# A change to a kernel

A Trainium2 kernel in raw Bass. Each change is traced through the code before it is run; then its result is given, and at the end why.

## The inputs

From the reference program:

~~~python
kernel_name = 'mk_vit_tower_d1_tok_img768_r4_dad0ba'
~~~

The reference program's inputs, by name, type and shape:

~~~text
x: float32 [16, 128, 192, 1]
L0_tok_dw_w: float32 [192, 1, 7, 1]
L0_tok_pw_w: float32 [192, 192]
L0_tok_pw_b: float32 [192]
L0_tok_ln_g: float32 [192]
L0_tok_ln_b: float32 [192]
L0_attn_W_attn: float32 [192, 576]
L0_attn_b_attn: float32 [576]
L0_attn_W_proj: float32 [192, 192]
L0_attn_b_proj: float32 [192]
L0_ffn_Wr: float32 [192, 8]
L0_ffn_w1: float32 [8, 192, 768]
L0_ffn_w3: float32 [8, 192, 768]
L0_ffn_w2: float32 [8, 768, 192]
L0_ffn_s1: float32 [192, 768]
L0_ffn_s3: float32 [192, 768]
L0_ffn_s2: float32 [768, 192]
~~~

## The kernel

This version passes the check below. Parts that the changes do not touch are left out, as marked.

~~~python
from contextlib import ExitStack
import concourse.bass as bass
from concourse import mybir
ALU = mybir.AluOpType
ACT = mybir.ActivationFunctionType
AX = mybir.AxisListType
F32 = mybir.dt.float32
F32R = mybir.dt.float32r
BF16 = mybir.dt.bfloat16
I32 = mybir.dt.int32
RADD = bass.bass_isa.ReduceOp.add
NB, L, D = 16, 128, 192
N = NB * L
DC = 96
DA, DB = 128, D - 128
DW = D + DB
HI_A, HI_LO_B, LO_A = range(3)
TAPS = 7
NH, HS = 12, 16
HG = 3
NG = NH // HG
NE, INNER = 8, 768
IC = INNER // 128
RW = DW + NE + 1
CAP = (N * 2 * 5 // 4) // NE
CT = CAP // 128
HALF = CAP // 2
GT = 4
GN = GT * L
NEG = -1.0e30
ACTIVE = range(-4, NB + 2)
FIRST, LAST = 2, 11
BITS = 30
class Tile:
    def __init__(self, const, reg=None):
        self.const, self.reg = const, reg
    def __add__(self, k):
        return Tile(self.const + k, self.reg)
    @property
    def v(self):
        return self.const if self.reg is None else self.reg * 2 + self.const
    @property
    def pair(self):
        return self.const // 2 if self.reg is None else self.reg + self.const // 2
    @property
    def parity(self):
        return self.const % 2
    def inside(self):
        return self.reg is not None or 0 <= self.const < NB
    def after(self, k):
        return self.reg is not None or self.const >= k
def vit_tower(nc, xT, dw, pwT, pw_b, ln_g, ln_b, wqkv, b_attn, wproj, b_proj, wr, w13, w2,
              s13, s2, out):
    with ExitStack() as ctx:
        def sb(name, shape, dt=F32, scope=ctx):
            return scope.enter_context(nc.sbuf_tensor(name, shape, dt))
        def ps(name, shape, dt=F32):
            return ctx.enter_context(nc.psum_tensor(name, shape, dt))
        def sem(name):
            return ctx.enter_context(nc.semaphore(name))
        slots_in = nc.dram_tensor("slots_in", [NE * CAP + 2 * N, RW], F32).ap()
        acc = nc.dram_tensor("acc", [1 + N + 2 * CAP, D], F32).ap()
# ... lines 63 to 67 left out
        H = sb("H", [128, NB, D])
        xn2 = sb("xn2", [128, NB, RW])
        xs = sb("xs", [128, 3, N], F32R)
        edesc = sb("edesc", [128, NB, NE])
        ebase = sb("ebase", [128, NB, NE])
        dump = sb("dump", [128, 2, NB])
        rt = sb("rt", [128, 8, NB, NE])
        RT = [rt[:, i] for i in range(8)]
        RS = [sb(f"rs{i}", [128, NB]) for i in range(4)]
        score = sb("score", [128, NB, NE])
        oh = sb("oh", [128, 2, NB, NE])
        wgt = sb("wgt", [128, 2, NB])
        thr = sb("thr", [128, NE], I32)
        digit = sb("digit", [128, 3, NE], I32)
        cand = sb("cand", [128, 3, NE], I32)
        above = rt[:, 3:6]
        cnt = sb("cnt", [128, 3, NE])
        tot = sb("tot", [128, 3, NE])
        ge = sb("ge", [128, 3, NE], I32)
        dst_i = sb("dst_i", [128, 2, NB], I32)
        spare = sb("spare", [128, 2, CT])
        unused = sb("unused", [128, CT])
        wslot = sb("wslot", [128, 2, CT])
        row_i = sb("row_i", [128, 2, CT], I32)
        segm = sb("segm", [128, NE, NB])
        raw_a = sb("raw_a", [128, 2, INNER])
        raw_b = sb("raw_b", [128, 2, INNER])
        raw_2 = sb("raw_2", [128, IC, D])
        wa = sb("wa", [128, 2, 2, 2, INNER], F32R)
        wb_hi = sb("wb_hi", [128, 2, 2, INNER], F32R)
        wb_lo = sb("wb_lo", [DB, 2, 2, INNER], F32R)
        w2s = sb("w2s", [128, 2, IC, 2, D], F32R)
        ctx_a = ExitStack()
        def sa(name, shape, dt=F32):
            return sb(name, shape, dt, ctx_a)
        xb = sa("xb", [DC, 2, 2, L + TAPS - 1])
        dw_sb = sa("dw_sb", [DC, 2, TAPS])
# ... lines 105 to 140 left out
        sg, gf = sgf[:, 0], sgf[:, 1]
        lgT = sgf[0:NE].rearrange("p a b n -> p (a b n)")
        G = sb("G", [128, 2, IC, CAP], F32R)
# ... lines 144 to 192 left out
        s_hi = sem("s_hi")
# ... lines 194 to 201 left out
        s_rt = sem("s_rt")
        s_rex = sem("s_rex")
        s_thr = sem("s_thr")
        s_cnt = sem("s_cnt")
        s_tot = sem("s_tot")
# ... lines 207 to 212 left out
        s_silu = sem("s_silu")
        s_mul = sem("s_mul")
        s_d = sem("s_d")
        s_ye = sem("s_ye")
        s_xt = sem("s_xt")
        s_xte = sem("s_xte")
        s_xhi = sem("s_xhi")
        s_add = [sem("s_add0"), sem("s_add1")]
        s_info = sem("s_info")
        s_sh = sem("s_sh")
        s_y1 = sem("s_y1")
        s_unused = sem("s_unused")
        s_wt = sem("s_wt")
        s_base = sem("s_base")
        s_out = sem("s_out")
        N_ZERO = -(-NE * CAP * RW // 128 // (2 * CT * D))
        N_WA = 6
        FREE = 2
        ADDED = 16 * CT
        SH = NB // GT
        POOL_LO = 2
        HI_AT = 3
        PIECES = 11
        EARLY = 3
        U_E0, D_E0 = SH * IC, SH * GT
        def search_at(grp, chunk=None, tile=None):
            if grp == 0:
                return tile is not None or chunk >= 2
            return grp == 1 and (chunk is not None or tile == 0)
        def steps(eng, body):
            for i in ACTIVE:
                if i < FIRST or i > LAST:
                    body(Tile(i))
                elif i == FIRST:
                    with eng.Fori(0, (LAST - FIRST + 1) // 2) as r:
                        body(Tile(FIRST, r))
                        body(Tile(FIRST + 1, r))
        block = ctx.enter_context(nc.Block())
        @block.sync
        def _(sp):
            def load_x(b):
                if b.after(2):
                    sp.wait_ge(s_conv, b.v * 14 - 14)
                sp.dma_start(xb[:, b.parity, :, :], xT[:, :, bass.ds(b.v, 1), :].rearrange(
                    "p c o n -> p c (o n)")).then_inc(s_x[b.parity], 16)
            load_x(Tile(0))
            sp.dma_start(dw_sb[:], dw).then_inc(s_wa, 16)
# ... lines 260 to 269 left out
            for half in (wr_raw[0:DB, 1], wr_raw[DB:128, 1]):
                sp.dma_start(half, wr[DA:D]).then_inc(s_sw, 16)
            def load_w(gate_up, w_down, hi=None, low=None):
                if low is not None:
                    sp.wait_ge(s_hiw, hi)
                    sp.wait_ge(s_low, low(4))
                sp.dma_start(raw_a[:], gate_up[0:DA]).then_inc(s_raw[0], 16)
                if low is not None:
                    sp.wait_ge(s_low, low(8))
                sp.dma_start(raw_b[0:DB], gate_up[DA:D]).then_inc(s_raw[1], 16)
                sp.dma_start(raw_b[DB:128], gate_up[DA:D]).then_inc(s_raw[1], 16)
                if low is not None:
                    sp.wait_ge(s_low, low(PIECES))
                sp.dma_start(raw_2[:], w_down).then_inc(s_raw[2], 16)
# ... lines 284 to 286 left out
            def load_expert(e):
                load_w(w13[bass.ds(e.v, 1)].rearrange("o p w n -> p (o w) n"),
                       w2[bass.ds(e.v, 1)].rearrange("o p c n -> p (o c) n"),
                       e.v * 3 + 3, lambda n: e.v * PIECES + n)
# ... lines 291 to 300 left out
            for grp in range(SH):
                sp.wait_ge(s_ye, GT * (grp + 1) + FREE)
                sp.dma_start(acc[1 + grp * GN:1 + (grp + 1) * GN, :].rearrange("(t p) d -> p t d", p=128),
                             H[:, grp * GT:(grp + 1) * GT, :]).then_inc(s_base, 16)
            def load_xg(e):
                sp.dma_start(xg[:, e.parity], slots_in[bass.ds(e.v * CAP, CAP), :].rearrange(
                    "(t p) d -> p t d", p=128)).then_inc(s_xg[e.parity], 16)
# ... lines 308 to 310 left out
            def expert(e):
                sp.wait_ge(s_xt, e.v * CT + CT)
                sp.wait_ge(s_info, e.v * 3 + 3)
                load_xg(e + 2)
                load_expert(e + 2)
# ... lines 316 to 323 left out
        def _(pool):
# ... lines 325 to 358 left out
            g.iota(dump[:], pattern=[[N, 2], [L, NB]], base=NE * CAP, channel_multiplier=1,
                   allow_small_or_imprecise_dtypes=True).then_inc(s_cst, 1)
            pool.wait_ge(s_bc, 16 * 3)
            def rsqrt(n, eps, done, b, stats):
                pool.wait_ge(s_l3 if n == 2 else s_ln, stats)
                g.tensor_tensor(ve[:, n], mv[:, n, 1:2], eps[:], ALU.add).then_inc(done, 1)
                pool.wait_ge(done, b.v * 2 + 1)
                g.tensor_tensor(rstd[:, n], ve[:, n], mhalf[:], ALU.pow).then_inc(done, 1)
            def split_lo(job, par, n):
                m, k = (n // 4, n % 4) if n < 8 else (2, n - 8)
                half, cols = k // 2, slice(k % 2 * (INNER // 2), (k % 2 + 1) * (INNER // 2))
                if m == 0:
                    lo, raw, hi = wa[:, par, 1, half, cols], raw_a[:, half, cols], wa[:, par, 0, half, cols]
                elif m == 1:
                    lo, raw, hi = wb_lo[:, par, half, cols], raw_b[0:DB, half, cols], wb_hi[0:DB, par, half, cols]
                else:
                    pair = slice(2 * k, 2 * k + 2)
                    lo, raw, hi = w2s[:, par, pair, 1], raw_2[:, pair], w2s[:, par, pair, 0]
                pool.wait_ge(s_hiw, job * 3 + (m + 1))
                g.tensor_tensor(lo, raw, hi.bitcast(F32), ALU.subtract).then_inc(s_low, 1)
            def g_lo(u, par, c, c0, n):
                pool.wait_ge(s_hi, u + 1)
                g.tensor_tensor(G[:, 1, c, c0:c0 + n], gf[:, par, 0:n], G[:, 0, c, c0:c0 + n].bitcast(F32),
                                ALU.subtract).then_inc(s_lo, 1)
            def norm(b, k):
                pool.wait_ge(s_rinv, b.v * NG + (k + 1))
                g.tensor_tensor(probs[:, k], probs[:, k],
                                rinv[:, HG * k:HG * (k + 1)].unsqueeze(2).to_broadcast([128, HG, L]),
                                ALU.mult).then_inc(s_norm, 1)
            def step(i):
# ... lines 389 to 398 left out
                if n.inside():
                    rsqrt(1, eps2, s_r2, n, n.v * 7 + 6)
                    pool.wait_ge(s_relu, n.v + 1)
                    g.tensor_tensor(H[:, bass.ds(n.v, 1)].rearrange("p o d -> p (o d)"), h1[:], bproj_bc[:],
                                    ALU.add).then_inc(s_h1b, 1)
                m = i + -1
                if m.inside():
                    rsqrt(2, eps2, s_r3, m, m.v * 5 + 3)
                if i.reg is None and i.const == 0:
                    for n in range(PIECES):
                        split_lo(0, 0, n)
            steps(pool, step)
            pool.wait_ge(s_zf, 1)
            for p in range(2):
                pool.dma_start(acc[1 + N + p * CAP:1 + N + (p + 1) * CAP, :].rearrange("(t p) d -> p t d", p=128),
                               ys[:, p]).then_inc(s_add[p], 16)
            done = 0
            def all_sums():
                nonlocal done
                done += 1
                pool.wait_ge(s_cnt, done)
                g.partition_all_reduce(tot[:].rearrange("p k e -> p (k e)"), cnt[:].rearrange("p k e -> p (k e)"),
                                       128, RADD).then_inc(s_tot, 1)
            for grp in range(POOL_LO):
                for c in range(IC):
                    if search_at(grp, chunk=c):
                        all_sums()
                    g_lo(grp * IC + c, c % 2, c, 0, GN)
                    if grp * IC + c < PIECES:
                        split_lo(1, 1, grp * IC + c)
                for t in range(GT):
                    if search_at(grp, tile=t):
                        all_sums()
            all_sums()
            pool.wait_ge(s_zero, 16 * N_ZERO)
            pool.wait_ge(s_hc, NB)
            pool.wait_ge(s_wt, 1)
            for j in range(2):
                pool.wait_ge(s_ix, j + 1)
                for t in range(NB):
                    pool.indirect_dma_start(slots_in, bass.IndirectOffsetOnAxis(ap=dst_i[:, j, t:t + 1], axis=0),
                                            xn2[:, t, :], None).then_inc(s_scat, 16)
            def rows_ready(e, t):
                if t == 0:
                    before = e.pair if e.parity == 0 else e.pair + 1
                    pool.wait_ge(s_add[1 - e.parity], before * ADDED + 16)
                pool.wait_ge(s_ye, e.v * CT + (D_E0 + t + 1 + FREE))
            def add_rows(e, t):
                pool.indirect_dma_start(acc, bass.IndirectOffsetOnAxis(ap=row_i[:, e.parity, t:t + 1], axis=0),
                                        ys[:, e.parity, t, :], None, compute_op=ALU.add,
                                        ).then_inc(s_add[e.parity], 16)
            def expert(e, more):
                for c in range(IC):
                    g_lo(e.v * (2 * IC) + (U_E0 + IC + c), c % 2, c, HALF, HALF)
                    if 1 <= c <= EARLY and more:
                        split_lo(e.v + 2, e.parity, c - 1)
                if more:
                    for n in range(EARLY, PIECES - CT):
                        split_lo(e.v + 2, e.parity, n)
                for t in range(CT):
                    rows_ready(e, t)
                    if more:
                        split_lo(e.v + 2, e.parity, PIECES - CT + t)
                    add_rows(e, t)
            pool.wait_ge(s_base, 16 * SH)
            with pool.Fori(0, NE // 2 - 1) as r:
                expert(Tile(0, r), True)
                expert(Tile(1, r), True)
            expert(Tile(NE - 2), True)
            expert(Tile(NE - 1), False)
        @block.scalar
        def _(act):
            s = nc.scalar
            def exp(b, k):
                act.wait_ge(s_max, b.v * NG + (k + 1))
                if b.after(1):
                    act.wait_ge(s_ptm, b.v * NG + (k + 1 - NG))
                for h in range(HG):
                    c = HG * k + h
                    last = s.activation(probs[:, k, h], bank_s[k][:, h * L:(h + 1) * L], ACT.Exp,
                                        bias=nmax[:, c:c + 1], accum_out=rsum[:, c:c + 1])
                last.then_inc(s_exp, 1)
            def evac_qv(b):
                act.wait_ge(s_qvm, b.v + 1)
                if b.after(1):
                    act.wait_ge(s_s, b.v * NG)
                s.activation(qT[:].rearrange("p c n -> p (c n)"), bank_qv[0:DC, 0:2 * L], ACT.Copy,
                             scale=float(HS) ** -0.5).then_inc(s_qv, 1)
                if b.after(2):
                    act.wait_ge(s_pv, b.v - 1)
                s.activation(vs[:, b.parity, :, 0:HS], bank_qv[:, 2 * L:2 * L + D].rearrange(
                    "p (h d) -> p h d", h=NH), ACT.Copy).then_inc(s_qv, 1)
            def relu(b):
                act.wait_ge(s_ln, b.v * 7 + 4)
                if b.after(1):
                    act.wait_ge(s_h1b, b.v)
                s.activation(h1[:], un[:], ACT.Relu).then_inc(s_relu, 1)
            def evac_pt(b, k):
                act.wait_ge(s_ptm, b.v * NG + (k + 1))
                if b.after(1):
                    act.wait_ge(s_pv, b.v)
                s.activation(pT[:, HG * k:HG * (k + 1)].rearrange("p h n -> p (h n)"),
                             bank_s[k][:, 0:HG * L], ACT.Copy).then_inc(s_pt, 1)
            def evac_o(b):
                act.wait_ge(s_pv, b.v + 1)
                if b.after(1):
                    act.wait_ge(s_proj, b.v)
                s.activation(oT[:].rearrange("p h n -> p (h n)"), bank_o[:, 0:HG * L], ACT.Copy).then_inc(s_o, 1)
            def evac_t2(b):
                act.wait_ge(s_t2, b.v + 1)
                s.activation(xs[:, HI_A:HI_LO_B + 1, bass.ds(b.v * L, L)],
                             bank_k[:, 0:2 * L].rearrange("p (c n) -> p c n", c=2), ACT.Copy).then_inc(s_xn2t, 1)
            def copy_rows(b):
                act.wait_ge(s_l3, b.v * 5 + 5)
                s.activation(H[:, bass.ds(b.v, 1)].rearrange("p o d -> p (o d)"), hrow[:], ACT.Copy)
                s.activation(xn2[:, bass.ds(b.v, 1), 0:DW].rearrange("p o d -> p (o d)"), xn2s[:], ACT.Copy).then_inc(s_hc, 1)
            def evac_t1(b):
                act.wait_ge(s_t1, b.v + 1)
                if b.after(1):
                    act.wait_ge(s_qvm, b.v)
                s.activation(xnT[0:DC].rearrange("p c n -> p (c n)"), bank_qv[0:DC, 0:2 * L],
                             ACT.Copy).then_inc(s_xnt, 1)
            def step(i):
                if i.inside():
# ... lines 523 to 538 left out
                if (i + -1).inside():
                    copy_rows(i + -1)
                if i.reg is None and i.const == 0:
                    split_hi(0)
            def split_hi(job, par=0, n=None):
                for k, (hi, raw) in enumerate(((wa[:, par, 0], raw_a[:]), (wb_hi[:, par], raw_b[:]),
                                               (w2s[:, par, :, 0], raw_2[:]))):
                    if n is None or k == n:
                        loads = 32 if k == 1 else 16
                        act.wait_ge(s_raw[k], job * loads + loads)
                        s.activation(hi, raw, ACT.Copy).then_inc(s_hiw, 1)
            act.wait_ge(s_cd, 4)
            steps(act, step)
            for k in range(N // 512):
                act.wait_ge(s_lg, k + 1)
                s.activation(lgT[:, 512 * k:512 * (k + 1)], up_a[k % 2][0:NE, 0:512], ACT.Copy).then_inc(s_lgc, 1)
            act.wait_ge(s_rt, 2)
            s.activation(RT[1][:], RT[1][:], ACT.Exp).then_inc(s_rex, 1)
            def silu(u, u_par, n):
                act.wait_ge(s_u, u + 1)
                act.wait_ge(s_mul, u + 1)
                s.activation(sg[:, u_par, 0:n], up_a[u_par][:, 0:n], ACT.Silu).then_inc(s_silu, 1)
            for c in range(IC):
                silu(c, c % 2, GN)
                if 1 <= c < 4:
                    split_hi(1, 1, c - 1)
            with act.Fori(1, SH) as grp:
                for c in range(IC):
                    silu(grp * IC + c, c % 2, GN)
            def expert(e, more):
                for hf in range(2):
                    for c in range(IC):
                        silu(e.v * (2 * IC) + (U_E0 + hf * IC + c), c % 2, HALF)
                        if hf == 0 and c == 3 and more:
                            act.wait_ge(s_d, e.v * CT + D_E0)
                        if HI_AT <= hf * IC + c < HI_AT + 3 and more:
                            split_hi(e.v + 2, e.parity, hf * IC + c - HI_AT)
                for t in range(CT):
                    if t == 0:
                        act.wait_ge(s_add[e.parity], e.pair * ADDED + 16)
                        act.wait_ge(s_info, e.v * 3 + 3)
                    act.wait_ge(s_d, e.v * CT + (D_E0 + t + 1))
                    s.activation(ys[:, e.parity, t, :], down[(e.const * CT + t) % 2][:, 0:D],
                                 ACT.Copy, scale=wslot[:, e.parity, t:t + 1]).then_inc(s_y1, 1)
            act.wait_ge(s_zero, 16 * N_ZERO)
            for p in range(2):
                act.wait_ge(s_add[p], 16)
            with act.Fori(0, NE // 2 - 1) as r:
                expert(Tile(0, r), True)
                expert(Tile(1, r), True)
            expert(Tile(NE - 2), True)
            expert(Tile(NE - 1), False)
        @block.tensor
        def _(pe):
            mm = nc.tensor.matmul
            def rows(c):
                return slice(0, DC + c)
            def pointwise(b):
                pe.wait_ge(s_conv, b.v * 14 + 14)
                if b.after(1):
                    pe.wait_ge(s_ln, b.v * 7 - 4)
                for c in range(2):
                    last = mm(bank_y[:, 0:D], cv[rows(c), b.parity, c], pw_sb[rows(c), c], start=c == 0, stop=c == 1)
                last.then_inc(s_y, 1)
            def turn_xn(b):
                pe.wait_ge(s_ln, b.v * 7 + 7)
                if b.after(1):
                    pe.wait_ge(s_qv, b.v * 2)
                for c in range(2):
                    last = nc.tensor.transpose(bank_qv[0:DC, c * L:(c + 1) * L], xn[:, c * DC:(c + 1) * DC], ident[:])
                last.then_inc(s_t1, 1)
# ... lines 610 to 628 left out
            def scores(b, banks):
# ... lines 630 to 632 left out
                for k in banks:
# ... lines 634 to 638 left out
                    mm(bank_s[k][:, 0:HG * L], identb[:], causal[:].rearrange("p h n -> p (h n)"),
                       start=False, stop=True).then_inc(s_s, 1)
            def turn_p(b):
                for k in range(NG):
                    pe.wait_ge(s_norm, b.v * NG + (k + 1))
                    for h in range(HG):
                        last = nc.tensor.transpose(bank_s[k][:, h * L:(h + 1) * L], probs[:, k, h], ident[:])
                    last.then_inc(s_ptm, 1)
            def pv(b):
                pe.wait_ge(s_qv, b.v * 2 + 2)
                pe.wait_ge(s_pt, b.v * NG + NG)
                if b.after(1):
                    pe.wait_ge(s_l3, b.v * 5 - 4)
                for h in range(NH):
                    j, q = h // 4, h % 4
                    last = mm(bank_o[32 * q:32 * q + 32, j * L:(j + 1) * L], vs[:, b.parity, h], pT[:, h],
                              start=True, stop=True)
                last.then_inc(s_pv, 1)
            def project(b):
                pe.wait_ge(s_o, b.v + 1)
                for j in range(HG):
                    last = mm(bank_o[:, 0:D], oT[:, j], wproj_sb[:, j], start=j == 0, stop=j == HG - 1)
                last.then_inc(s_proj, 1)
            def turn_xn2(b):
                pe.wait_ge(s_l3, b.v * 5 + 5)
                if b.reg is not None or b.const + 2 < NB:
                    pe.wait_ge(s_kbd, b.v * 2 + 6)
                if b.after(1):
                    pe.wait_ge(s_xlo, b.v * 2)
                for c in range(2):
                    last = nc.tensor.transpose(bank_k[:, c * L:(c + 1) * L], xn2s[:, c * DA:(c + 1) * DA], ident[:])
                last.then_inc(s_t2, 1)
# ... lines 671 to 693 left out
            def split_product(bank, w, x):
                hi_a, lo_a, hi_b, lo_b = w
                mm(bank, hi_a, x(HI_A), start=True, stop=False)
                mm(bank, hi_a, x(LO_A), start=False, stop=False)
                mm(bank, lo_a, x(HI_A), start=False, stop=False)
                mm(bank, hi_b, x(HI_LO_B), start=False, stop=False)
                return mm(bank, lo_b, x(HI_LO_B, DB), start=False, stop=True)
            def tokens(c0):
                return lambda part, rows=128: xs[0:rows, part, bass.ds(c0, GN)]
            pe.wait_ge(s_wrs, 5)
            pe.wait_ge(s_xlo, 2 * NB)
            for k in range(N // GN):
                if k >= 2:
                    pe.wait_ge(s_lgc, k - 1)
                split_product(up_a[k % 2][:, 0:GN], (wr_sp[:, 0], wr_sp[:, 2], wr_sp[:, 1], wr_sp[0:DB, 3]),
                              tokens(GN * k)).then_inc(s_lg, 1)
            pe.wait_ge(s_lgc, N // 512)
            for t in range(NB):
                last = nc.tensor.transpose(turn[0][:, t * NE:(t + 1) * NE], lgT[:, t * L:(t + 1) * L], ident[0:NE, 0:NE])
            last.then_inc(s_lgt, 1)
            def up(u, par, w, c, x, n):
                cs = slice(c * 128, (c + 1) * 128)
                pe.wait_ge(s_mul, u + 1)
                for k, bank in enumerate((up_a, up_b)):
                    last = split_product(bank[par][:, 0:n], (wa[:, w, 0, k, cs], wa[:, w, 1, k, cs],
                                                             wb_hi[:, w, k, cs], wb_lo[:, w, k, cs]), x)
                last.then_inc(s_u, 1)
            def down_tile(d, par, u_done, c0, w):
                pe.wait_ge(s_lo, u_done + FREE)
                pe.wait_ge(s_ye, d + 1)
                for c in range(IC):
                    hi, lo = G[:, 0, c, c0:c0 + 128], G[:, 1, c, c0:c0 + 128]
                    mm(down[par][:, 0:2 * D], hi, w2s[:, w, c].rearrange("p h d -> p (h d)"), start=c == 0,
                       stop=False)
                    last = mm(down[par][:, 0:D], lo, w2s[:, w, c, 0], start=False, stop=c == IC - 1)
                last.then_inc(s_d, 1)
            def ranks(n):
                pe.wait_ge(s_pre, 2 * n + 1)
                m = RT[4 + n]
                mm(turn[1][:, 0:NB * NE], tri[:], m[:].rearrange("p t e -> p (t e)"), start=True, stop=True)
                mm(turn[1][:, 128:128 + NB * NE], ones[:], m[:].rearrange("p t e -> p (t e)"),
                   start=True, stop=True).then_inc(s_lgt, 1)
            def shared(grp, counts=False):
                for c in range(IC):
                    up(grp * IC + c, c % 2, 0, c, tokens(grp * GN), GN)
                    if counts and c % 2 == 0 and c < 4:
                        ranks(c // 2)
                for t in range(GT):
                    down_tile(grp * GT + t, t % 2, grp * IC + IC, t * 128, 0)
            pe.wait_ge(s_low, PIECES)
            with pe.Fori(0, POOL_LO) as grp:
                shared(grp)
            for grp in range(POOL_LO, SH):
                shared(grp, grp == POOL_LO)
            def turn_slots(e, t):
                if t == 0:
                    pe.wait_ge(s_xg[e.parity], e.pair * 16 + 16)
                if e.reg is not None or e.const * CT + t >= 2:
                    pe.wait_ge(s_xte, e.v * CT + (t - 1))
                for c in range(2):
                    last = nc.tensor.transpose(turn[(e.const * CT + t) % 2][:, c * 128:(c + 1) * 128],
                                               xg[:, e.parity, t, c * DA:(c + 1) * DA], ident[:])
                last.then_inc(s_xt, 1)
            def expert(e, more):
                p, w = e.parity, (e + 1).parity
                pe.wait_ge(s_low, e.v * PIECES + (PIECES + 8))
                pe.wait_ge(s_xte, e.v * CT + CT)
                for hf in range(2):
                    for c in range(IC):
                        up(e.v * (2 * IC) + (U_E0 + hf * IC + c), c % 2, w, c,
                           lambda part, rows=128: xgs[0:rows, p, part, hf * HALF:(hf + 1) * HALF], HALF)
                        if hf == 1 and c < CT and more:
                            turn_slots(e + 1, c)
                pe.wait_ge(s_low, e.v * PIECES + 2 * PIECES)
                for t in range(CT):
                    u_done = U_E0 + (IC if (t + 1) * 128 <= HALF else 2 * IC)
                    down_tile(e.v * CT + (D_E0 + t), (e.const * CT + t) % 2, e.v * (2 * IC) + u_done, t * 128, w)
            for t in range(CT):
                turn_slots(Tile(0), t)
            with pe.Fori(0, NE // 2 - 1) as r:
                expert(Tile(0, r), True)
                expert(Tile(1, r), True)
            expert(Tile(NE - 2), True)
            expert(Tile(NE - 1), False)
        @block.vector
        def _(dve):
# ... lines 780 to 783 left out
            v.memset(wr_sp[:].bitcast(F32), 0.0).then_inc(s_wrs, 1)
            v.memset(thr[:], 0).then_inc(s_cd, 1)
            for k in range(3):
                v.memset(digit[:, k], (k + 1) << (BITS - 2)).then_inc(s_cd, 1)
            dve.wait_ge(s_cst, 1)
            dve.wait_ge(s_wa, 16 * N_WA)
# ... lines 790 to 792 left out
            def conv(b, part):
# ... lines 794 to 798 left out
                for k in taps:
                    for c in range(2):
                        acc, src = cv[0:DC, b.parity, c], xb[:, b.parity, c, k:k + L]
                        if k == 0:
                            v.tensor_scalar(acc, src, dw_sb[:, c, k:k + 1], None, ALU.mult).then_inc(s_conv, 1)
                        else:
                            dve.wait_ge(s_conv, b.v * 14 + (2 * k + c - 1))
                            v.scalar_tensor_tensor(acc, src, dw_sb[:, c, k:k + 1], acc, ALU.mult,
                                                   ALU.add).then_inc(s_conv, 1)
            def maxima(b, k):
                dve.wait_ge(s_s, b.v * NG + (k + 1))
                v.tensor_reduce(nmax[:, HG * k:HG * (k + 1)], bank_s[k][:, 0:HG * L].rearrange(
                    "p (h n) -> p h n", h=HG), AX.X, ALU.max, negate=True).then_inc(s_max, 1)
            def inverse(b, k):
                dve.wait_ge(s_exp, b.v * NG + (k + 1))
                if b.after(1):
                    dve.wait_ge(s_norm, b.v * NG + (k + 1 - NG))
                v.reciprocal(rinv[:, HG * k:HG * (k + 1)], rsum[:, HG * k:HG * (k + 1)]).then_inc(s_rinv, 1)
            def keys(b, m):
                if m == 0:
                    dve.wait_ge(s_k, b.v + 1)
                    if b.after(1):
                        dve.wait_ge(s_s, b.v * NG)
                v.tensor_tensor(kbd[:, m], bank_k[0:DC, m * L:(m + 1) * L].unsqueeze(1).to_broadcast([DC, 6, L]),
                                headmask[:].unsqueeze(2).to_broadcast([DC, 6, L]), ALU.mult).then_inc(s_kbd, 1)
            def ln1_stats(b):
                dve.wait_ge(s_y, b.v + 1)
                v.bn_stats(st[:, 0], bank_y[:, 0:D]).then_inc(s_ln, 1)
                dve.wait_ge(s_ln, b.v * 7 + 1)
                if b.after(1):
                    dve.wait_ge(s_r1, b.v * 2)
                v.memset(carry[:, 0:1], 0.0)
                v.bn_aggr(mv[:, 0], st[:, 0]).then_inc(s_ln, 1)
                dve.wait_ge(s_ln, b.v * 7 + 2)
            def ln1_apply(b):
                v.scalar_tensor_tensor(tn[:], bank_y[:, 0:D], mv[:, 0, 0:1], g_bc[:], ALU.subtract,
                                       ALU.mult).then_inc(s_ln, 1)
                dve.wait_ge(s_ln, b.v * 7 + 3)
                dve.wait_ge(s_r1, b.v * 2 + 2)
                if b.after(1):
                    dve.wait_ge(s_relu, b.v)
                v.scalar_tensor_tensor(un[:], tn[:], rstd[:, 0], b_bc[:], ALU.mult, ALU.add).then_inc(s_ln, 1)
            def ln2_stats(b):
                dve.wait_ge(s_relu, b.v + 1)
                v.bn_stats(st[:, 1], h1[:]).then_inc(s_ln, 1)
                dve.wait_ge(s_ln, b.v * 7 + 5)
                if b.after(1):
                    dve.wait_ge(s_r2, b.v * 2)
                v.memset(carry[:, 1:2], 0.0)
                v.bn_aggr(mv[:, 1], st[:, 1]).then_inc(s_ln, 1)
                dve.wait_ge(s_ln, b.v * 7 + 6)
            def ln2_apply(b):
                dve.wait_ge(s_r2, b.v * 2 + 2)
                if b.after(1):
                    dve.wait_ge(s_t1, b.v)
                v.tensor_scalar(xn[:], h1[:], mv[:, 1, 0:1], rstd[:, 1], ALU.subtract, ALU.mult).then_inc(s_ln, 1)
            def split_wr():
                dve.wait_ge(s_sw, 48)
                dve.wait_ge(s_wrs, 1)
                v.tensor_copy(wr_sp[:, 0:2, 0:NE], wr_raw[:]).then_inc(s_wrs, 2)
                dve.wait_ge(s_wrs, 3)
                v.tensor_tensor(wr_sp[:, 2:4, 0:NE], wr_raw[:], wr_sp[:, 0:2, 0:NE].bitcast(F32),
                                ALU.subtract).then_inc(s_wrs, 2)
            def lo_rows(b):
                cols = bass.ds(b.v * L, L)
                dve.wait_ge(s_xn2t, b.v + 1)
                v.tensor_tensor(xs[:, LO_A, cols], bank_k[:, 0:L], xs[:, HI_A, cols].bitcast(F32),
                                ALU.subtract).then_inc(s_xlo, 1)
                v.tensor_tensor(xs[DB:128, HI_LO_B, cols], bank_k[DB:128, L:2 * L],
                                xs[DB:128, HI_LO_B, cols].bitcast(F32), ALU.subtract).then_inc(s_xlo, 1)
            def ln3(b):
# ... lines 870 to 872 left out
                if b.after(1):
                    dve.wait_ge(s_hc, b.v)
                v.tensor_tensor(hrow[:], bank_o[:, 0:D], row, ALU.add).then_inc(s_l3, 1)
                dve.wait_ge(s_l3, b.v * 5 + 1)
                v.bn_stats(st[:, 2], hrow[:]).then_inc(s_l3, 1)
# ... lines 878 to 880 left out
            def ln3_apply(b):
                dve.wait_ge(s_l3, b.v * 5 + 3)
                dve.wait_ge(s_r3, b.v * 2 + 2)
                if b.after(1):
                    dve.wait_ge(s_t2, b.v)
                for cols, src in ((slice(0, D), slice(0, D)), (slice(D, DW), slice(DA, D))):
                    v.tensor_scalar(xn2s[:, cols], hrow[:, src], mv[:, 2, 0:1], rstd[:, 2], ALU.subtract,
                                    ALU.mult).then_inc(s_l3, 1)
            def taps(x, parts):
                if x.inside():
                    for part in parts:
                        conv(x, part)
# ... lines 893 to 934 left out
            def link(ins, k=1):
                chain[0] += 1
                ins.then_inc(s_rt, 1)
                dve.wait_ge(s_rt, chain[0])
            def wide(ap):
                return ap.unsqueeze(2).to_broadcast([128, NB, NE])
            def softmax():
                dve.wait_ge(s_lgt, 1)
                lg = turn[0][:, 0:NB * NE].rearrange("p (t e) -> p t e", e=NE)
                link(v.tensor_reduce(RS[0][:], lg, AX.X, ALU.max))
                link(v.tensor_tensor(RT[1][:], lg, wide(RS[0][:]), ALU.subtract))
                dve.wait_ge(s_rex, 1)
                link(v.tensor_reduce(RS[1][:], RT[1][:], AX.X, ALU.add))
                link(v.reciprocal(RS[2][:], RS[1][:]))
                link(v.tensor_tensor(RT[0][:], RT[1][:], wide(RS[2][:]), ALU.mult))
            def best(j):
                link(v.tensor_reduce(RS[j][:], RT[0][:], AX.X, ALU.max))
                link(v.tensor_tensor(RT[1][:], RT[0][:], wide(RS[j][:]), ALU.is_equal))
                link(v.tensor_tensor(RT[1][:], RT[1][:], edesc[:], ALU.mult))
                link(v.tensor_reduce(RS[2][:], RT[1][:], AX.X, ALU.max))
                link(v.tensor_tensor(oh[:, j], edesc[:], wide(RS[2][:]), ALU.is_equal))
            def first_choice():
                best(0)
                link(v.scalar_tensor_tensor(RT[0][:].rearrange("p t e -> p (t e)"),
                                            oh[:, 0].rearrange("p t e -> p (t e)"), -2.0,
                                            RT[0][:].rearrange("p t e -> p (t e)"), ALU.mult, ALU.add))
            def second_choice():
                best(1)
                link(v.tensor_tensor(RS[2][:], RS[0][:], RS[1][:], ALU.add))
                link(v.tensor_scalar(RS[2][:], RS[2][:], 1e-9, None, ALU.max))
                link(v.reciprocal(RS[3][:], RS[2][:]))
                for j in range(2):
                    link(v.tensor_tensor(wgt[:, j], RS[j][:], RS[3][:], ALU.mult))
                    link(v.tensor_tensor(RT[1 + j][:], oh[:, j], wide(wgt[:, j]), ALU.mult))
                link(v.tensor_tensor(RT[3][:], oh[:, 0], oh[:, 1], ALU.add))
                link(v.tensor_tensor(RT[1][:], RT[1][:], RT[2][:], ALU.add))
                link(v.scalar_tensor_tensor(score[:].rearrange("p t e -> p (t e)"),
                                            RT[3][:].rearrange("p t e -> p (t e)"), 1.0,
                                            RT[1][:].rearrange("p t e -> p (t e)"), ALU.subtract, ALU.add))
                v.tensor_copy(xn2[:, :, DW:DW + NE], RT[1][:]).then_inc(s_wt, 1)
            def over(ap):
                return ap.unsqueeze(1).to_broadcast([128, NB, NE])
            def search_count():
                k = len(searched)
                searched.append(k)
                w = 8 * k
                v.tensor_tensor(cand[:], thr[:].unsqueeze(1).to_broadcast([128, 3, NE]), digit[:],
                                ALU.bitwise_or).then_inc(s_thr, 1)
                dve.wait_ge(s_thr, w + 1)
                v.tensor_tensor(above[:], score[:].unsqueeze(1).to_broadcast([128, 3, NB, NE]),
                                cand[:].bitcast(F32).unsqueeze(2).to_broadcast([128, 3, NB, NE]),
                                ALU.is_ge).then_inc(s_thr, 1)
                v.tensor_scalar(digit[:], digit[:], 2, None, ALU.logical_shift_right).then_inc(s_thr, 1)
                dve.wait_ge(s_thr, w + 3)
                v.tensor_reduce(cnt[:], above[:].rearrange("p k t e -> p k e t"), AX.X, ALU.add).then_inc(s_cnt, 1)
            def search_take():
                k = len(searched) - 1
                w = 8 * k
                dve.wait_ge(s_tot, k + 1)
                v.tensor_scalar(ge[:], tot[:], float(CAP), None, ALU.is_ge).then_inc(s_thr, 1)
                for m in range(3):
                    dve.wait_ge(s_thr, w + 4 + m)
                    v.copy_predicated(thr[:], ge[:, m], cand[:, m]).then_inc(s_thr, 1 if m < 2 else 2)
                dve.wait_ge(s_thr, w + 8)
            searched = []
            def gated(u, par, c, c0, n, lo=False):
                dve.wait_ge(s_silu, u + 1)
                dve.wait_ge(s_lo, u + 1)
                v.tensor_tensor(gf[:, par, 0:n], sg[:, par, 0:n], up_b[par][:, 0:n], ALU.mult).then_inc(s_mul, 1)
                dve.wait_ge(s_mul, u + (FREE + 1))
                v.tensor_copy(G[:, 0, c, c0:c0 + n], gf[:, par, 0:n]).then_inc(s_hi, 1)
                if lo:
                    dve.wait_ge(s_hi, u + 1)
                    dve.wait_ge(s_lo, u + FREE)
                    v.tensor_tensor(G[:, 1, c, c0:c0 + n], gf[:, par, 0:n], G[:, 0, c, c0:c0 + n].bitcast(F32),
                                    ALU.subtract).then_inc(s_lo, 1)
            def add_shared(d, par, tile):
                dve.wait_ge(s_d, d + 1)
                row = H[:, tile]
                v.tensor_tensor(row, down[par][:, 0:D], row, ALU.add).then_inc(s_sh, 1)
                dve.wait_ge(s_sh, d + 1)
                v.tensor_tensor(row, down[par][:, D:2 * D], row, ALU.add).then_inc(s_ye, 1)
            def masks():
                t = thr[:].bitcast(F32)
                link(v.tensor_tensor(RT[3][:], score[:], over(t), ALU.is_gt))
                link(v.tensor_reduce(cnt[:, 0], RT[3][:].rearrange("p t e -> p e t"), AX.X, ALU.add))
                v.sem_inc(s_cnt, 1)
                v.tensor_tensor(RT[4][:], score[:], over(t), ALU.is_equal).then_inc(s_pre, 1)
            def ranks(n, mask, res):
# ... lines 1024 to 1029 left out
                sc = RT[7][:].rearrange("p t e -> p (t e)")
                link(v.tensor_tensor_scan(sc, segm[:].rearrange(flat), tr.rearrange(flat), 0.0, ALU.mult, ALU.add))
                link(v.tensor_tensor(sc, sc, tr.rearrange(flat), ALU.subtract))
                link(v.tensor_tensor(res, turn[1][:, 0:NB * NE].rearrange("p (t e) -> p t e", e=NE),
                                     sc.rearrange("p (e t) -> p t e", e=NE), ALU.add))
            def keep():
                ranks(0, RT[4], RT[1][:])
                dve.wait_ge(s_tot, BITS // 2 + 1)
                link(v.tensor_tensor(RT[1][:], RT[1][:], over(tot[:, 0]), ALU.add))
                link(v.tensor_scalar(RT[1][:], RT[1][:], float(CAP), None, ALU.is_lt))
                link(v.tensor_tensor(RT[1][:], RT[1][:], RT[4][:], ALU.mult))
                link(v.tensor_tensor(RT[5][:], RT[1][:], RT[3][:], ALU.add))
                v.sem_inc(s_pre, 2)
            def slots():
                ranks(1, RT[5], RT[1][:])
                link(v.tensor_tensor(RT[1][:], RT[1][:], ebase[:], ALU.add))
            def place(j):
                link(v.tensor_tensor(RT[2][:], oh[:, j], RT[1][:], ALU.mult))
                link(v.tensor_reduce(RS[0][:], RT[2][:], AX.X, ALU.add))
                link(v.tensor_tensor(RT[2][:], oh[:, j], RT[5][:], ALU.mult))
                link(v.tensor_reduce(RS[1][:], RT[2][:], AX.X, ALU.add))
                link(v.tensor_tensor(RS[0][:], RS[0][:], dump[:, j], ALU.subtract))
                link(v.tensor_tensor(RS[0][:], RS[0][:], RS[1][:], ALU.mult))
                link(v.tensor_tensor(dst_i[:, j], RS[0][:], dump[:, j], ALU.add))
                v.sem_inc(s_ix, 1)
            softmax()
            for grp in range(POOL_LO):
                for c in range(IC):
                    search = search_at(grp, chunk=c)
                    if search:
                        search_count()
                    gated(grp * IC + c, c % 2, c, 0, GN)
                    if search:
                        search_take()
                    if grp == 0 and c < 2:
                        (first_choice, second_choice)[c]()
                for t in range(GT):
                    add_shared(grp * GT + t, t % 2, grp * GT + t)
                    if search_at(grp, tile=t):
                        search_count()
                        search_take()
            masks()
            for grp in range(POOL_LO, SH):
                for c in range(IC):
                    gated(grp * IC + c, c % 2, c, 0, GN, lo=True)
                    if grp == POOL_LO:
                        if c == 0:
                            keep()
                        elif c == 2:
                            slots()
                        elif c == 3:
                            place(0)
                        elif c == 4:
                            place(1)
                for t in range(GT):
                    add_shared(grp * GT + t, t % 2, grp * GT + t)
            def slot_info(e):
                p = e.parity
                dve.wait_ge(s_xg[p], e.pair * 16 + 16)
                dve.wait_ge(s_add[p], e.pair * ADDED + 16)
                v.tensor_copy(wslot[:, p], xg[:, p, :, bass.ds(e.v + DW, 1)].rearrange(
                    "p t o -> p (t o)")).then_inc(s_info, 1)
                v.tensor_scalar(unused[:], xg[:, p, :, RW - 1], 0.0, None, ALU.is_equal).then_inc(s_info, 1)
                dve.wait_ge(s_info, e.v * 3 + 2)
                v.tensor_tensor(unused[:], unused[:], spare[:, p], ALU.mult).then_inc(s_unused, 1)
                dve.wait_ge(s_unused, e.v + 1)
                v.tensor_tensor(row_i[:, p], unused[:], xg[:, p, :, RW - 1], ALU.add).then_inc(s_info, 1)
            def turned(e, t):
                p, cols = e.parity, slice(t * 128, (t + 1) * 128)
                bank = turn[(e.const * CT + t) % 2]
                dve.wait_ge(s_xt, e.v * CT + (t + 1))
                v.tensor_copy(xgs[:, p, HI_A:HI_LO_B + 1, cols],
                              bank[:, 0:256].rearrange("p (c n) -> p c n", c=2)).then_inc(s_xhi, 1)
                dve.wait_ge(s_xhi, e.v * CT + (t + 1))
                v.tensor_tensor(xgs[:, p, LO_A, cols], bank[:, 0:128], xgs[:, p, HI_A, cols].bitcast(F32), ALU.subtract)
                v.tensor_tensor(xgs[DB:128, p, HI_LO_B, cols], bank[DB:128, 128:256],
                                xgs[DB:128, p, HI_LO_B, cols].bitcast(F32), ALU.subtract).then_inc(s_xte, 1)
            def expert(e, more):
                for hf in range(2):
                    for c in range(IC):
                        gated(e.v * (2 * IC) + (U_E0 + hf * IC + c), c % 2, c, hf * HALF, HALF, lo=hf == 0)
                        if hf == 1 and c < CT and more:
                            if c == 0:
                                slot_info(e + 1)
                            turned(e + 1, c)
                for t in range(CT):
                    row = ys[:, e.parity, t, :]
                    dve.wait_ge(s_y1, e.v * CT + (t + 1))
                    v.scalar_tensor_tensor(row, down[(e.const * CT + t) % 2][:, D:2 * D],
                                           wslot[:, e.parity, t:t + 1], row, ALU.mult, ALU.add).then_inc(s_ye, 1)
            slot_info(Tile(0))
            for t in range(CT):
# ... lines 1122 to 1127 left out
_OUT = (NB, L, D)
def kernel(x, L0_tok_dw_w, L0_tok_pw_w, L0_tok_pw_b, L0_tok_ln_g, L0_tok_ln_b, L0_attn_W_attn,
# ... lines 1130 to 1134 left out
    def chunks(w):
        w = np.asarray(w)
        return np.ascontiguousarray(np.moveaxis(w.reshape(w.shape[:-2] + (2, DC, w.shape[-1])), -3, -2))
    def inner(w):
        w = np.asarray(w)
        return np.ascontiguousarray(np.moveaxis(w.reshape(w.shape[:-2] + (IC, 128, w.shape[-1])), -3, -2))
# ... lines 1141 to 1162 left out
    ins = [nc.dram_tensor(n, a.shape, mybir.dt.from_np(a.dtype), kind="ExternalInput").ap() for n, a in arrays.items()]
    out = nc.dram_tensor("out", _OUT, F32, kind="ExternalOutput").ap()
# ... lines 1165 to 1168 left out
~~~

## The check

Each version is built for the chip and then run in the instruction-level simulator with its race detector on. The run must end, and the outputs must be finite and agree with the reference within bounds. A version can fail by a data race, a semaphore race, a deadlock, NaN or inf, wrong values, a read of memory that it has not written, or a refusal by the build. The simulator fills memory that was never written with NaN and refuses most reads of bytes that still belong to an earlier tile.

## Change 1, to the kernel above

~~~diff
--- before.py
+++ after.py
@@ -83,7 +83,8 @@
         above = rt[:, 3:6]
         cnt = sb("cnt", [128, 3, NE])
         tot = sb("tot", [128, 3, NE])
-        ge = sb("ge", [128, 3, NE], I32)
+        reach = sb("reach", [128, 3, NE])
+        two = sb("two", [128, NE], I32)
         dst_i = sb("dst_i", [128, 2, NB], I32)
         spare = sb("spare", [128, 2, CT])
         unused = sb("unused", [128, CT])
@@ -230,15 +231,16 @@
         FREE = 2
         ADDED = 16 * CT
         SH = NB // GT
-        POOL_LO = 2
+        PLACE = 2
+        HELP = PLACE + 1
         HI_AT = 3
         PIECES = 11
-        EARLY = 3
+        EARLY = 5
         U_E0, D_E0 = SH * IC, SH * GT
         def search_at(grp, chunk=None, tile=None):
             if grp == 0:
                 return tile is not None or chunk >= 2
-            return grp == 1 and (chunk is not None or tile == 0)
+            return grp == 1 and (chunk is not None or tile == -1)
         def steps(eng, body):
             for i in ACTIVE:
                 if i < FIRST or i > LAST:
@@ -419,17 +421,18 @@
                 pool.wait_ge(s_cnt, done)
                 g.partition_all_reduce(tot[:].rearrange("p k e -> p (k e)"), cnt[:].rearrange("p k e -> p (k e)"),
                                        128, RADD).then_inc(s_tot, 1)
-            for grp in range(POOL_LO):
+            for grp in range(HELP):
                 for c in range(IC):
                     if search_at(grp, chunk=c):
                         all_sums()
                     g_lo(grp * IC + c, c % 2, c, 0, GN)
                     if grp * IC + c < PIECES:
                         split_lo(1, 1, grp * IC + c)
-                for t in range(GT):
+                for t in range(-1, GT):
                     if search_at(grp, tile=t):
                         all_sums()
-            all_sums()
+                if grp == PLACE - 1:
+                    all_sums()
             pool.wait_ge(s_zero, 16 * N_ZERO)
             pool.wait_ge(s_hc, NB)
             pool.wait_ge(s_wt, 1)
@@ -558,13 +561,19 @@
                 act.wait_ge(s_u, u + 1)
                 act.wait_ge(s_mul, u + 1)
                 s.activation(sg[:, u_par, 0:n], up_a[u_par][:, 0:n], ACT.Silu).then_inc(s_silu, 1)
-            for c in range(IC):
-                silu(c, c % 2, GN)
-                if 1 <= c < 4:
-                    split_hi(1, 1, c - 1)
-            with act.Fori(1, SH) as grp:
+            def g_hi(u, par, c):
+                act.wait_ge(s_mul, u + (FREE + 1))
+                s.activation(G[:, 0, c, 0:GN], gf[:, par, 0:GN], ACT.Copy).then_inc(s_hi, 1)
+            for grp in range(SH):
                 for c in range(IC):
-                    silu(grp * IC + c, c % 2, GN)
+                    u = grp * IC + c
+                    silu(u, c % 2, GN)
+                    if grp < HELP and c >= 1:
+                        g_hi(u - 1, (c - 1) % 2, c - 1)
+                    if grp == 0 and 1 <= c < 4:
+                        split_hi(1, 1, c - 1)
+                if grp < HELP:
+                    g_hi(grp * IC + IC - 1, (IC - 1) % 2, IC - 1)
             def expert(e, more):
                 for hf in range(2):
                     for c in range(IC):
@@ -741,10 +750,10 @@
                 for t in range(GT):
                     down_tile(grp * GT + t, t % 2, grp * IC + IC, t * 128, 0)
             pe.wait_ge(s_low, PIECES)
-            with pe.Fori(0, POOL_LO) as grp:
+            with pe.Fori(0, PLACE) as grp:
                 shared(grp)
-            for grp in range(POOL_LO, SH):
-                shared(grp, grp == POOL_LO)
+            for grp in range(PLACE, SH):
+                shared(grp, grp == PLACE)
             def turn_slots(e, t):
                 if t == 0:
                     pe.wait_ge(s_xg[e.parity], e.pair * 16 + 16)
@@ -977,7 +986,7 @@
             def search_count():
                 k = len(searched)
                 searched.append(k)
-                w = 8 * k
+                w = 6 * k
                 v.tensor_tensor(cand[:], thr[:].unsqueeze(1).to_broadcast([128, 3, NE]), digit[:],
                                 ALU.bitwise_or).then_inc(s_thr, 1)
                 dve.wait_ge(s_thr, w + 1)
@@ -989,20 +998,24 @@
                 v.tensor_reduce(cnt[:], above[:].rearrange("p k t e -> p k e t"), AX.X, ALU.add).then_inc(s_cnt, 1)
             def search_take():
                 k = len(searched) - 1
-                w = 8 * k
+                w = 6 * k
                 dve.wait_ge(s_tot, k + 1)
-                v.tensor_scalar(ge[:], tot[:], float(CAP), None, ALU.is_ge).then_inc(s_thr, 1)
-                for m in range(3):
-                    dve.wait_ge(s_thr, w + 4 + m)
-                    v.copy_predicated(thr[:], ge[:, m], cand[:, m]).then_inc(s_thr, 1 if m < 2 else 2)
-                dve.wait_ge(s_thr, w + 8)
+                v.tensor_scalar(reach[:], tot[:], float(CAP), None, ALU.is_ge).then_inc(s_thr, 1)
+                dve.wait_ge(s_thr, w + 4)
+                with nc.allow_low_precision("counts up to three"):
+                    v.tensor_reduce(two[:], reach[:].rearrange("p k e -> p e k"), AX.X, ALU.add).then_inc(s_thr, 1)
+                dve.wait_ge(s_thr, w + 5)
+                v.scalar_tensor_tensor(thr[:], two[:], BITS - 2 - 2 * k, thr[:], ALU.logical_shift_left,
+                                       ALU.bitwise_or).then_inc(s_thr, 1)
+                dve.wait_ge(s_thr, w + 6)
             searched = []
-            def gated(u, par, c, c0, n, lo=False):
+            def gated(u, par, c, c0, n, hi=True, lo=False):
                 dve.wait_ge(s_silu, u + 1)
                 dve.wait_ge(s_lo, u + 1)
                 v.tensor_tensor(gf[:, par, 0:n], sg[:, par, 0:n], up_b[par][:, 0:n], ALU.mult).then_inc(s_mul, 1)
-                dve.wait_ge(s_mul, u + (FREE + 1))
-                v.tensor_copy(G[:, 0, c, c0:c0 + n], gf[:, par, 0:n]).then_inc(s_hi, 1)
+                if hi:
+                    dve.wait_ge(s_mul, u + (FREE + 1))
+                    v.tensor_copy(G[:, 0, c, c0:c0 + n], gf[:, par, 0:n]).then_inc(s_hi, 1)
                 if lo:
                     dve.wait_ge(s_hi, u + 1)
                     dve.wait_ge(s_lo, u + FREE)
@@ -1053,36 +1066,33 @@
                 link(v.tensor_tensor(dst_i[:, j], RS[0][:], dump[:, j], ALU.add))
                 v.sem_inc(s_ix, 1)
             softmax()
-            for grp in range(POOL_LO):
+            for grp in range(SH):
+                help = grp < HELP
                 for c in range(IC):
                     search = search_at(grp, chunk=c)
                     if search:
                         search_count()
-                    gated(grp * IC + c, c % 2, c, 0, GN)
+                    gated(grp * IC + c, c % 2, c, 0, GN, hi=not help, lo=not help)
                     if search:
                         search_take()
                     if grp == 0 and c < 2:
                         (first_choice, second_choice)[c]()
-                for t in range(GT):
-                    add_shared(grp * GT + t, t % 2, grp * GT + t)
-                    if search_at(grp, tile=t):
-                        search_count()
-                        search_take()
-            masks()
-            for grp in range(POOL_LO, SH):
-                for c in range(IC):
-                    gated(grp * IC + c, c % 2, c, 0, GN, lo=True)
-                    if grp == POOL_LO:
+                    if grp == PLACE:
                         if c == 0:
                             keep()
                         elif c == 2:
                             slots()
+                            place(0)
                         elif c == 3:
-                            place(0)
-                        elif c == 4:
                             place(1)
-                for t in range(GT):
-                    add_shared(grp * GT + t, t % 2, grp * GT + t)
+                for t in range(-1, GT):
+                    if t >= 0:
+                        add_shared(grp * GT + t, t % 2, grp * GT + t)
+                    if search_at(grp, tile=t):
+                        search_count()
+                        search_take()
+                    if grp == PLACE - 1 and t == 0:
+                        masks()
             def slot_info(e):
                 p = e.parity
                 dve.wait_ge(s_xg[p], e.pair * 16 + 16)
~~~

### Trace

1. Hunks, in order.
- SBUF: `ge` (I32 [128,3,NE]) goes; `reach` (F32, same size) and `two` (I32 [128,NE]) come, so 32 bytes of growth per partition.
- Constants: `POOL_LO` becomes `PLACE = 2` and `HELP = 3`; `EARLY` goes from 3 to 5; `search_at` for group 1 takes `tile == -1` in place of `tile == 0`.
- Pool: `g_lo` for groups 0-2; tile loop `range(-1, GT)`; the final `all_sums()` moves to the end of group 1.
- Scalar: `g_hi` writes `G[:, 0]` and increments `s_hi` for groups 0-2; `Fori` is unrolled.
- Tensor: `POOL_LO` renamed `PLACE`.
- Vector: `search_count`/`search_take` use `w = 6 * k`, `reach`, `two` and a shift; `gated` gains `hi`; the group loops merge; `masks` moves to group 1, t == 0; `place(0)` and `place(1)` move one chunk earlier.

2. Space and names. 32 bytes of growth is small. Every printed use of `ge` and `POOL_LO` is replaced. `reach` is written by `tensor_scalar` before `two` reads it, and `two` before the shift reads it, with `s_thr` waits between.

3. `s_thr`: round k increments for `cand`, `above`, `digit` (3), then `reach`, `two`, `thr` (3), six in all. Waits are `w+1`, `w+3`, `w+4`, `w+5`, `w+6` with `w = 6k`. Round 0 ends at 6, round 1 at 12. These agree.

4. Value of a round. The three candidates rise, so their counts fall and `reach` is a run of ones followed by zeros; the sum is the digit 0..3. Shifting it by `BITS - 2 - 2k` and ORing it into `thr` equals what three `copy_predicated` did. At k = 0 the shift is 28 and at k = 14 it is 0. Shift and OR are both raw-bit operations on int32.

5. `s_hi` has two writers: scalar for u = 0..17, vector from u = 18. Could the vector's increment for 18 meet a wait meant for 17? `gated(18)` waits `s_silu` >= 19, and `silu(18)` follows `g_hi(17)` in the scalar queue, strict FIFO by the Trainium skill's PSUM page. Also, `add_shared(8)` waits for a down tile that waits `s_lo` >= 20; `FREE` offsets that by 2, so all of g_lo 0..17 are done. Both increments are ordered.

6. `gf` reuse: `g_hi(u)` reads `gf[par]`, and `gated(u+2)` rewrites it. `gated(u+2)` waits `s_lo` >= u+3, which is `g_lo(u)` done, which waited `s_hi` >= u+1. That closes it.

7. Deadlock between scalar and vector? `silu(u)` waits `s_mul` >= u+1, i.e. gated(u-2) after the offset of 2; then `g_hi(u-1)` needs gated(u-1), which needs only silu(u-1). At chunk 2 the vector's `search_take` waits for Pool's `all_sums`, which follows `g_lo(1)`, which needs `g_hi(1)` after `silu(2)`; `silu(2)` needs only gated(0). Pool's `split_lo(1, 1, 0)` needs `split_hi(1, 1, 0)` at scalar chunk 1, reached after `silu(1)` and `g_hi(0)`. At group ends `g_hi(5)` is issued before `silu(6)`. No cycle.

8. `EARLY = 5`: CAP = 2048*2*5//4/8 = 640, CT = 5, PIECES - CT = 6. Pieces 0..4 go at c = 1..5, piece 5 in the next loop, 6..10 in the tile loop: eleven, each once. Piece 4 needs `s_hiw` of the second matrix, done by scalar at index 4 of the first half. The destination parity belongs to the previous expert, whose down tiles scalar awaited by `s_d` before `split_hi`. It holds.

9. How many search rounds run now? Before: group 0 chunks 2..5 (4), tiles 0..3 (4), group 1 chunks 0..5 (6), tile 0 (1): 15 = BITS // 2. After: group 0 chunks 2..5 (4); then `for t in range(-1, GT)` calls `search_at(0, tile=-1)`, and `return tile is not None or chunk >= 2` is true for -1, so tiles -1..3 give 5; group 1 chunks 6; tile -1 gives 1. The total is 16. Pool uses the same function and loop, so it too makes 16 sums, and no hang follows from the extra round.

10. Round k = 15 then has digits 3<<28 and below shifted right by 30, i.e. 0, 0, 0. All candidates equal `thr`, whose count is at least CAP, so `reach` is 1, 1, 1 and `two` is 3. The shift amount is `BITS - 2 - 2 * 15` = -2. As an unsigned pattern it exceeds 31, and the Trainium skill's page on DVE scalar operands says such shifts give 0, leaving `thr` unchanged. How the builder takes a negative immediate is not shown.

11. What else counts rounds? `masks` increments `s_cnt` to 17 and Pool's last `all_sums` is number 17, raising `s_tot` to 17. `keep` still has `dve.wait_ge(s_tot, BITS // 2 + 1)`, that is 16. In the passing version 16 was the masks sum; now 16 was already reached in round k = 15, where `search_take` waits `s_tot` >= 16. So the wait in `keep` no longer covers the seventeenth `partition_all_reduce`.

12. Does anything else order that write of `tot` before `keep` reads `over(tot[:, 0])`? Pool's order is g_lo(11), all_sums 16, all_sums 17, g_lo(12). Before `keep`, the vector runs add_shared 4..7, whose down tiles wait `s_lo` >= 14, i.e. g_lo 0..11, all before sum 17. `gated(12)` waits `s_lo` >= 13, i.e. g_lo 0..10, and `s_silu` >= 13; `silu(12)` depends on `s_u` and `s_mul`, neither from Pool. Tensor `ranks(0)` waits `s_pre` from the vector only. Part of the vector `ranks` is left out; the printed PE side that feeds it has no link to Pool's sum 17. The write and the read of `tot` therefore have no order. If the read came first it would take round 15's counts and wrong keep masks.

13. The other moves: `place(0)` after `slots` at c = 2 and `place(1)` at c = 3 are chained by `link`; tensor `ranks(1)` at c = 2 waits `s_pre` >= 3, from the single increment in `masks` and the 2 in `keep`. `s_ix` still rises to 1 and 2. Nothing further there.

14. Weighing: the extra sixteenth round leaves `keep` waiting one count too low, so Pool's write of `tot` races with the vector's read on every schedule. A refusal of the shift by -2 at build time would come earlier but is only possible, and wrong values would come later. The forecast is a data race on `tot`.

Verdict before the run: it fails with a data race (chance of passing: 5 in 100).

### Result

The version failed with a data race.

~~~text
RaceCondition: Single-core race (core 0)
READ(tot) without proper synchronization with prior op WRITE(tot) which is Pool instruction #276, but this READ is only synchronized with Pool instructions through #275.
Prior Instruction I-649 :  PL PartitionAllReduce wait:S[s_cnt]>=17 out=[dt.float32@tot_set:[[24, 128], [1, 24]]] in=[dt.float32@cnt_set:[[24, 128], [1, 24]]] isa_opcode=240 verify=True op_name=PartitionAllReduce _channels=128 _reduce_op=ReduceOp.add  update:S[s_tot]++1
Current Instruction I-5528 : DVE TensorTensor wait:S[s_tot]>=16 out=[dt.float32@rt_set+128:[[1024, 128], [1, 128]]] in=[dt.float32@rt_set+128:[[1024, 128], [1, 128]], dt.float32@tot_set:[[24, 128], [0, 16], [1, 8]]] op=AluOpType.add  update:S[s_rt]++1
~~~

## Trying a fix

Steps 9, 11 and 12 hold. The message pairs Pool's write of `tot` behind `s_cnt` >= 17 with `keep`'s read behind `s_tot` >= 16. `search_at(0, tile=-1)` must be false: fifteen searches match both `BITS // 2` and the shift `BITS - 2 - 2 * k`, whereas raising the wait would keep the surplus round.

~~~diff
--- before.py
+++ after.py
@@ -240,5 +240,5 @@
         def search_at(grp, chunk=None, tile=None):
             if grp == 0:
-                return tile is not None or chunk >= 2
+                return chunk >= 2 if tile is None else tile >= 0
             return grp == 1 and (chunk is not None or tile == -1)
         def steps(eng, body):
~~~

Group 0 now gives 4 + 4 searches and group 1 gives 6 + 1, fifteen on Vector and Pool alike. The sum for `masks` becomes number 16, which the wait in `keep` covers, and the last shift is 0. The main risk is a second fault behind the first race: `place` moved earlier, the `s_hi` handover at u = 18, or `EARLY = 5`. The printed waits order all three, so a pass is likely. Chance of passing: 88 in 100.

The patched version passed the check.

The run confirms that the race on `tot` is gone and no second fault shows; the patched version was not run on a chip. The patch cures the fault. It gives up only the surplus search before group 0's tiles. "`search_at(0, tile=-1)` must be false" is too strong: with `chunk >= 3` in place of `chunk >= 2`, the shared predicate would also give fifteen searches; that was not run.

## Why change 1 failed

The deciding rule, from the code and the message, is that a wait must cover the write it guards. Before the change fifteen rounds made the sum for `masks` the one that `keep` counted. A chip would be exposed too: the Trainium skill's overview calls unsynchronised access by two engines to the same memory a real hazard, and a stale `tot` could give wrong keep masks (not run).

The trace in hindsight. The forecast was right, and for the right cause: steps 9, 11 and 12 decided it.

Step 10 is false in "whose count is at least CAP": 2048 tokens with two choices over 8 experts average 512, below CAP = 640, so at least one expert stays at `thr` 0 with a smaller count, where `reach` and `two` are 0.

Step 7 is false in "needs only silu(u-1)" and "needs only gated(0)": `gated` also waits `s_lo`, and `silu` also waits `s_u`; no cycle arises from either, and the patched version ran to its end.

The first result settles step 10's open doubt about the build: the program with the shift of -2 was built and reached the race check. Step 12 left part of the vector `ranks` unseen; the message confirms that nothing there orders the pair.

To carry over. When a change alters the range or the predicate of a loop whose rounds raise a semaphore, recount the rounds, those at new indices such as -1 included. Then compare the total with every wait or constant that assumes it, such as `BITS // 2 + 1`.
